# A change to a kernel

A Trainium2 kernel in raw Bass. Each change is traced through the code before it is run; then its result is given, and at the end why.

## The inputs

From the reference program:

~~~python
kernel_name = 'mk_pixart_seq_d1_seqx_r2_87c654'
~~~

The reference program's inputs, by name, type and shape:

~~~text
x: float32 [16, 224, 512]
cond_1024: float32 [16, 512]
ctx_1024: float32 [16, 750, 512]
L0_xcond_W_mod: float32 [512, 3072]
L0_xcond_b_mod: float32 [3072]
L0_xcond_W_qkv: float32 [512, 1536]
L0_xcond_b_qkv: float32 [1536]
L0_xcond_W_proj: float32 [512, 512]
L0_xcond_b_proj: float32 [512]
L0_xcond_W_qc: float32 [512, 512]
L0_xcond_b_qc: float32 [512]
L0_xcond_W_kvc: float32 [512, 1024]
L0_xcond_b_kvc: float32 [1024]
L0_xcond_W_cproj: float32 [512, 512]
L0_xcond_b_cproj: float32 [512]
L0_xcond_W_mlp1: float32 [512, 2048]
L0_xcond_b_mlp1: float32 [2048]
L0_xcond_W_mlp2: float32 [2048, 512]
L0_xcond_b_mlp2: float32 [512]
~~~

## The kernel

This version passes the check below. Parts that the changes do not touch are left out, as marked.

~~~python
from contextlib import ExitStack
import concourse.bass as bass
from concourse import mybir
ALU = mybir.AluOpType
ACT = mybir.ActivationFunctionType
F32 = mybir.dt.float32
F32R = mybir.dt.float32r
AX_X = mybir.AxisListType.X
P = 128
B, N, H = 16, 224, 512
S = 750
NH, HD = 16, 32
MLP = 4 * H
KC = H // P
HPG = P // HD
QT, QN = 2, N // 2
ST, SN = 6, S // 6
SHALF = (4 * SN, 2 * SN)
TERMS = 3
# ... lines 20 to 25 left out
class Batch:
# ... lines 27 to 29 left out
    def plus(self, d):
        return Batch(self.c + d, self.i)
    def index(self):
        return self.i * 2 + self.c
    def n(self, per, k):
        return self.i * (2 * per) + (self.c * per + k)
    def pair(self, per, k=0):
        return self.i * per + ((self.c // 2) * per + k)
def wait(eng, sem, value):
    if not (isinstance(value, int) and value <= 0):
        eng.wait_ge(sem, value)
# ... lines 41 to 48 left out
    def sb(name, shape, dt=F32):
        return ctx.enter_context(nc.sbuf_tensor(f"{phase}_{name}", shape, dt))
# ... lines 51 to 53 left out
    def sem(name):
        sems.append(nc.alloc_semaphore(f"{phase}_{name}"))
        return sems[-1]
# ... lines 57 to 61 left out
def self_phase(nc, x, cond_t, w_mod, b_mod, w_qkv, b_qkv_t, w_proj, b_proj, w_qc, b_qc_t, gates, x1, qc, mod_t,
               context, w_kvc, wqkv, wqkv_raw, wkv, wkv_raw, c_in, ident, neg_half, eps):
    with ExitStack() as ctx:
        sb, ps, sem = alloc(nc, ctx, "self")
        wproj = [sb(f"wproj_{s}", [P, KC, H], F32R) for s in "hl"]
        wqc_at = nc.sbuf_base
        wqc = [sb(f"wqc_{s}", [P, KC, H], F32R) for s in "hl"]
# ... lines 69 to 75 left out
        ROWS = TERMS * HD + 2
        xv = sb("xv", [P, KC, N])
        xT = [sb(f"xT_{s}", [P, KC, N], F32R) for s in "hl"]
# ... lines 79 to 82 left out
        yT = [sb(f"yT_{s}", [P, KC, N], F32R) for s in "hl"]
        oT_at = nc.sbuf_base
        oT = [sb(f"oT_{s}", [P, KC, N], F32R) for s in "hl"]
# ... lines 86 to 91 left out
        nat = [sb(f"nat_{s}", [P, KC, N], F32R) for s in "hl"]
        natq = [sb(f"natq_{s}", [P, KC, N], F32R) for s in "hl"]
        kst = sb("kst", [ROWS, 2, HPG, KC, N], F32R)
        qst_at = nc.sbuf_base
        qst = sb("qst", [ROWS, 2, HPG, KC, N], F32R)
# ... lines 97 to 101 left out
        nmax = sb("nmax", [QN, 2, QT, HPG])
        nsplit = sb("nsplit", [QN, 2, QT, 2, HPG], F32R)
        mrow = sb("mrow", [2 * HPG, N], F32R)
# ... lines 105 to 114 left out
        sc_ps = [ps(f"sc_ps{i}") for i in range(2)]
# ... lines 116 to 131 left out
        scored, maxed, m_h, m_l, m_ps, m_row, m_in = (sem(s) for s in ("scored", "maxed", "m_h", "m_l", "m_ps", "m_row", "m_in"))
        turned, exped, p_summed, constant = (sem(s) for s in ("turned", "exped", "p_summed", "constant"))
# ... lines 134 to 163 left out
        FILL = [[("c", 1, 1), ("k", 0, 0)], [("k", 0, 1)], [("k", 1, 0)], [("k", 1, 1), ("ty", 0, 0)],
# ... lines 165 to 190 left out
        def far(b):
            return b.c < B - 2
# ... lines 193 to 198 left out
        def late_group(b, h, att, prv):
            if h % HPG != (LAG + HPG) % HPG:
                return []
            g = (h - LAG - HPG) // HPG
            if g >= 0:
                return [(b, g)] if att else []
            return [(b.plus(-1), g + KC)] if prv else []
        @block.sync
        def _(sp):
# ... lines 208 to 210 left out
            def stack(b, low_done, src, dst, sems, terms):
                sp.wait_ge(low_done, b.n(2, 2))
                wait(sp, turned, b.n(NH, -NH))
                for j in range(HPG):
                    done = first_q[j] if sems is q_stacked and b.c == 0 else sems[b.par]
                    for r in range(TERMS):
                        sp.dma_start(dst[HD * r:HD * r + HD, b.par, j].bitcast(F32),
                                     src[terms[r]][HD * j:HD * j + HD].bitcast(F32)).then_inc(done, 16)
            def place_maxima(b, g):
                sp.wait_ge(m_row, b.n(KC, g + 1))
                sp.dma_start(qst[TERMS * HD:ROWS, b.par, :, g].bitcast(F32), mrow[:].bitcast(F32)).then_inc(m_in, 16)
# ... lines 222 to 318 left out
        def _(pe):
# ... lines 320 to 346 left out
            def score(b, h):
# ... lines 348 to 351 left out
                if h < HPG and b.c == 0:
                    pe.wait_ge(first_q[h], 16 * TERMS)
                wait(pe, maxed, b.n(NH, h - 1))
# ... lines 355 to 359 left out
            def turn_maxima(b, g, old):
                pe.wait_ge(m_l, b.n(KC, g + 1))
                if g == 0 and b.c > 0:
                    pe.wait_ge(m_row, b.n(KC, 0))
# ... lines 364 to 367 left out
                elif g == 3 and far(b):
                    pe.wait_ge(xT_v, b.plus(2).n(2, 2))
                else:
                    pe.wait_ge(m_row, b.n(KC, g))
                for t in range(QT):
                    last = pe.transpose(tx_ps[0:2 * HPG, t * QN:(t + 1) * QN], nsplit[:, g % 2, t].rearrange("p s j -> p (s j)").bitcast(F32),
                                        ident[0:QN, 0:QN])
                last.then_inc(m_ps, 1)
            def score_t(b, h):
                g, j = h // HPG, h % HPG
                if j == 0:
                    pe.wait_ge(m_in, b.n(16 * KC, 16 * (g + 1)))
# ... lines 380 to 384 left out
                for kt in range(QT):
                    last = pe.matmul(st_ps[h % 2][0:QN, kt * N:(kt + 1) * N], kst[:, b.par, j, g, kt * QN:(kt + 1) * QN],
                                     qst[:, b.par, j, g, :], start=True, stop=True)
                last.then_inc(turned, 1)
            def pv(b, g):
# ... lines 390 to 396 left out
                for kt in range(QT):
                    for j in range(HPG):
                        ch = g * P + j * HD
                        last = pe.matmul(or_ps[HD * j:HD * j + HD, 0:N], vt[:, b.par, kt, ch:ch + HD], prT[:, slot(g * HPG + j), kt],
                                         start=kt == 0, stop=kt == QT - 1)
                last.then_inc(pv_done, 1)
            def sums(b, g):
                pe.wait_ge(p_summed, b.n(NH, HPG * (g + 1)))
                for j in range(HPG):
                    last = pe.matmul(or_ps[HD * j:HD * j + HD, R0:R0 + N], ones[:], psum[:, slot(g * HPG + j)], start=True, stop=True)
                last.then_inc(sum_ps, 1)
            def fill(b, kind, c, part, o):
# ... lines 409 to 426 left out
            def turn_x(b, c, o):
# ... lines 428 to 431 left out
                else:
                    pe.wait_ge(m_row, b.n(KC, 3))
                trans(x_in, c, xhat1, o, xT_ps)
            def turn_y(b, c, o, att):
                if c == 1:
                    pe.wait_ge(yT_l, o.n(2, 1))
                elif att:
                    pe.wait_ge(m_row, b.n(KC, 1))
                else:
                    pe.wait_ge(m_row, B * KC)
# ... lines 442 to 451 left out
            def turn_rows(bank, src, done):
                for n in range(2):
                    for k in range(KC):
                        at = (n * KC + k) * B
                        last = pe.transpose(bank[:, at:at + B], src(n, k), ident[0:B, 0:B])
                last.then_inc(done, 1)
            def body(b, att, nxt, prv, old):
                for h in range(NH):
                    for o, l in late(b, h, att, prv):
                        score_t(o, l)
                    work = fills(b, h, "kqvpc")
                    for f in work[0:1]:
                        fill(b, *f)
# ... lines 465 to 470 left out
                    for f in work[1:]:
                        fill(b, *f)
# ... lines 473 to 475 left out
                    for o, g in late_group(b, h, att, prv):
# ... lines 477 to 498 left out
            keep_warm(pe, pj_ps[0], ident, 16)
            start = Batch(-1)
            for h in range(NH):
                for f in fills(start, h, "kqvpc"):
                    fill(start, *f)
# ... lines 504 to 509 left out
        def _(dve):
            def stats(b, src, ready, value, st, mv, s_stats, s_mv):
                for t in range(QT):
                    wait(dve, ready, value(t))
                    last = dve.bn_stats(st[:, t], src[:, t])
                last.then_inc(s_stats, 1)
                dve.wait_ge(s_stats, b.n(1, 1))
                dve.memset(turn[:], 0.0)
                for t in range(QT):
                    last = dve.bn_aggr(mv[:, t], st[:, t])
                last.then_inc(s_mv, 1)
            def neg_mean(b, mv, rs, nm, s_rstd, s_nmr):
                dve.wait_ge(s_rstd, b.n(1, 1))
                dve.scalar_tensor_tensor(out=nm[:], in0=mv[:, :, 0], scalar=-1.0, in1=rs[:], op0=ALU.mult, op1=ALU.mult).then_inc(s_nmr, 1)
# ... lines 524 to 533 left out
            def lows(b, c, high, low, bias, first_chunk, dst):
                dve.wait_ge(high, b.n(2, c + 1))
                for m in range(2):
                    last = dve.scalar_tensor_tensor(out=dst[1][:, 2 * c + m], in0=pj_ps[c][:, m * N:(m + 1) * N],
                                                    scalar=bias[:, first_chunk + m:first_chunk + m + 1],
                                                    in1=dst[0][:, 2 * c + m].bitcast(F32), op0=ALU.add, op1=ALU.subtract)
# ... lines 540 to 546 left out
            def low_o(b, g):
                dve.wait_ge(oT_h, b.n(KC, g + 1))
                dve.scalar_tensor_tensor(out=oT[1][:, g], in0=ou[:], scalar=bqkv[:, 2 * KC + g:2 * KC + g + 1],
                                         in1=oT[0][:, g].bitcast(F32), op0=ALU.add, op1=ALU.subtract).then_inc(oT_l, 1)
            def low_y(b, c):
                dve.wait_ge(yT_h, b.n(2, c + 1))
                dve.tensor_tensor(yT[1][:, 2 * c:2 * c + 2], tx_ps[:, 0:2 * N].rearrange("p (m n) -> p m n", m=2),
                                  yT[0][:, 2 * c:2 * c + 2].bitcast(F32), ALU.subtract).then_inc(yT_l, 1)
            def low_wkv(k):
                dve.wait_ge(wkv_h, k + 1)
                dve.tensor_tensor(wkv[1][:, k], wkv_raw[:, k], wkv[0][:, k].bitcast(F32), ALU.subtract).then_inc(wkv_l, 1)
# ... lines 558 to 569 left out
            def row_max(b, h):
                g, j = h // HPG, h % HPG
                dve.wait_ge(scored, b.n(NH, h + 1))
                dve.tensor_reduce(nmax[:, g % 2, :, j], sc_ps[h % 2][0:QN, 0:QT * N].rearrange("p (t k) -> p t k", t=QT), AX_X, ALU.max,
                                  negate=True).then_inc(maxed, 1)
            def split_maxima(b, g):
                dve.wait_ge(maxed, b.n(NH, HPG * (g + 1)))
                wait(dve, m_ps, b.n(KC, g - 1))
                dve.tensor_copy(nsplit[:, g % 2, :, 0], nmax[:, g % 2]).then_inc(m_h, 1)
                dve.wait_ge(m_h, b.n(KC, g + 1))
                dve.tensor_tensor(nsplit[:, g % 2, :, 1], nmax[:, g % 2], nsplit[:, g % 2, :, 0].bitcast(F32), ALU.subtract).then_inc(m_l, 1)
            def copy_maxima(b, g):
                dve.wait_ge(m_ps, b.n(KC, g + 1))
                wait(dve, m_in, b.n(16 * KC, 16 * g))
                dve.tensor_copy(mrow[:], tx_ps[0:2 * HPG, 0:N]).then_inc(m_row, 1)
            def normalize(b, g):
                dve.wait_ge(sum_ps, b.n(KC, g + 1))
                wait(dve, o_done, b.n(KC, g))
                dve.reciprocal(rb[:], or_ps[:, R0:R0 + N]).then_inc(inverted, 1)
                dve.wait_ge(pv_done, b.n(KC, g + 1))
                dve.wait_ge(inverted, b.n(KC, g + 1))
                dve.tensor_tensor(ou[:], or_ps[:, 0:N], rb[:], ALU.mult).then_inc(o_done, 1)
# ... lines 592 to 600 left out
            def body(b, att, nxt, prv, old):
                z, y2, far_b = b.plus(-1), b.plus(-2), b.plus(2)
                for h in range(NH):
                    if h % HPG == HPG - 1 and att:
                        copy_maxima(b, h // HPG)
                    for o, g in late_group(b, h - 2, att, prv):
                        normalize(o, g)
# ... lines 608 to 611 left out
                    if h % HPG == HPG - 2 and att:
                        split_maxima(b, h // HPG)
# ... lines 614 to 621 left out
                    if h in LOW_O and prv:
                        low_o(z, LOW_O[h])
                    if far(b) and h == 6:
                        stats(far_b, x_in, x_loaded, lambda t: far_b.n(16, 0), st1, mv1, stats1, mvs1)
                    if far(b) and h == 8:
                        neg_mean(far_b, mv1, rs1, nm1, rstd1, nmr1)
                    if prv and h == 15:
                        stats(z, y, summed, lambda t: z.n(2, t + 1), st2, mv2, stats2, mvs2)
                    if old and h == 0:
                        neg_mean(y2, mv2, rs2, nm2, rstd2, nmr2)
# ... lines 632 to 649 left out
            def low_w(i):
                raw, high, low, factor = CHUNKS[i]
                dve.wait_ge(w_h, i + 1)
                dve.scalar_tensor_tensor(out=low, in0=raw, scalar=factor, in1=high.bitcast(F32), op0=ALU.mult,
                                         op1=ALU.subtract).then_inc(w_l, 1)
# ... lines 655 to 686 left out
            stats(a, x_in, x_first, lambda t: 16, st1, mv1, stats1, mvs1)
            neg_mean(a, mv1, rs1, nm1, rstd1, nmr1)
            dve.memset(kst[TERMS * HD:ROWS, 0].bitcast(F32), 1.0).then_inc(even_ones, 1)
# ... lines 690 to 697 left out
            for c in range(2):
# ... lines 699 to 701 left out
                dve.tensor_tensor(xT[1][:, at], xv[:, at], xT[0][:, at].bitcast(F32), ALU.subtract).then_inc(xT_l, 1)
# ... lines 703 to 707 left out
            for h in range(NH):
# ... lines 709 to 715 left out
                if h == 1:
                    stats(a.plus(1), x_in, x_loaded, lambda t: 16, st1, mv1, stats1, mvs1)
                if h == 2:
                    neg_mean(a.plus(1), mv1, rs1, nm1, rstd1, nmr1)
# ... lines 720 to 727 left out
        def _(act):
# ... lines 729 to 751 left out
            def exps(b, h):
                g, j = h // HPG, h % HPG
                act.wait_ge(turned, b.n(NH, h + 1))
                wait(act, p_summed, b.n(NH, h - (HPG if j else 2 * HPG) + 1))
                wait(act, pv_done, b.n(KC, g if j else g - 1))
                act.activation(prT[:, slot(h)], st_ps[h % 2][0:QN, 0:QT * N].rearrange("p (k t) -> p k t", k=QT), ACT.Exp).then_inc(exped, 1)
# ... lines 758 to 766 left out
            def evict(kind, c, part, o):
# ... lines 768 to 773 left out
                if kind == "q" and part == 1:
                    for j in range(HPG) if c == 0 and o.c == 1 else ():
                        act.wait_ge(first_q[j], 16 * TERMS)
# ... lines 777 to 788 left out
            def body(b, att, nxt, prv, old):
                z, y2 = b.plus(-1), b.plus(-2)
                for h in range(NH):
                    for o, l in late(b, h, att, prv):
# ... lines 793 to 797 left out
                    if far(b) and h in (13, 14):
# ... lines 799 to 801 left out
                    if h in HIGH_O and prv:
                        high_o(z, HIGH_O[h])
                    if far(b) and h in (9, 10):
                        apply_ln(b.plus(2), h - 9, x_in, x_in, rs1, nm1, nmr1, xhat1)
                    for t in range(QT) if old and h == 1 else ():
# ... lines 807 to 822 left out
            for t in range(QT):
# ... lines 824 to 840 left out
        def _(pool):
            def rstd(b, mv, ve, rs, s_mv, s_ve, s_rstd):
                pool.wait_ge(s_mv, b.n(1, 1))
                pool.tensor_tensor(ve[:], mv[:, :, 1], eps[0:QN, 0:QT], ALU.add).then_inc(s_ve, 1)
                pool.wait_ge(s_ve, b.n(1, 1))
                pool.tensor_tensor(rs[:], ve[:], neg_half[0:QN, 0:QT], ALU.pow).then_inc(s_rstd, 1)
            def low_x(b, c):
                at = slice(2 * c, 2 * c + 2)
                pool.wait_ge(xT_h, b.n(2, c + 1))
                pool.tensor_tensor(xT[1][:, at], xv[:, at], xT[0][:, at].bitcast(F32), ALU.subtract).then_inc(xT_l, 1)
# ... lines 851 to 874 left out
            def body(b, att, nxt, prv, old):
                a, z, y2, far_b = b.plus(1), b.plus(-1), b.plus(-2), b.plus(2)
                for h in range(NH):
# ... lines 878 to 881 left out
                    for o, l in late(b, h, att, prv):
                        sum_p(o, l)
                    if h in (14, 15) and far(b):
# ... lines 885 to 889 left out
                    if h == 7 and far(b):
# ... lines 891 to 893 left out
                    if h in (12, 13) and prv:
# ... lines 895 to 897 left out
            pool.memset(ident[:], 0.0)
# ... lines 899 to 902 left out
            pool.affine_select(out=ident[:], in_=ident[:], compare_op=ALU.not_equal, fill=1.0, base=0,
# ... lines 904 to 907 left out
            pool.memset(kst[TERMS * HD:ROWS, 1].bitcast(F32), 1.0).then_inc(odd_ones, 1)
# ... lines 909 to 916 left out
def cross_phase(nc, ctx_in_dram, b_kvc_t, qc, o_dram, wkv, c_in, cT, nat, pieces, ident, neg_half, eps):
    with ExitStack() as ctx:
        sb, ps, sem = alloc(nc, ctx, "cross")
        ROWS = TERMS * HD + 2
        bkv = sb("bkv", [P, 2 * KC])
        kst = sb("kst", [ROWS, KC, HPG, S], F32R)
        qst = sb("qst", [ROWS, KC, HPG, N], F32R)
        vt = sb("vt", [SN, 2, ST, H])
        prT = sb("prT", [SN, HPG + 1, ST, N])
        ou = sb("ou", [P, 2, N])
# ... lines 927 to 936 stand in the diff
        mv = sb("mv", [SN, ST, 2])
        ve, rs, nm = sb("ve", [SN, ST]), sb("rs", [SN, ST]), sb("nm", [SN, ST])
        sc_ps = [ps(f"sc_ps{u}") for u in range(3)]
        even_ps = ps("even_ps")
        tr_ps = [ps(f"tr_ps{i}") for i in range(2)]
        odd_ps = ps("odd_ps")
# ... lines 943 to 949 left out
        cT_ps, cT_h, cT_l = sem("cT_ps"), sem("cT_h"), sem("cT_l")
        k_ps, k_h, k_l = sem("k_ps"), sem("k_h"), sem("k_l")
        v_ps, v_done = sem("v_ps"), sem("v_done")
# ... lines 953 to 959 stand in the diff
        STACK, QSTACK = 16 * HPG * TERMS, 16 * TERMS
        UNITS = (((0, 0, SHALF[0], 0),), ((1, 0, SHALF[0], 0),), ((0, SHALF[0], SHALF[1], 0), (1, SHALF[0], SHALF[1], SHALF[1])))
# ... lines 962 to 968 stand in the diff
        FIRST_TILES = {10: (0,), 11: (1, 2), 12: (3,), 13: (4, 5)}
        LAG = 6
        block = ctx.enter_context(nc.Block())
# ... lines 972 to 974 left out
        def far(b):
            return not (isinstance(b.i, int) and b.c > B - 3)
# ... lines 977 to 980 left out
        def fill_at(b, h, kinds):
            return [(f, b) for f in FILL[h] if f[0] in kinds and exists(b, f[0])]
        def evicted(b, fill):
            kind, *where = fill
            o = b.plus(OF[kind])
            if kind == "k":
# ... lines 987 to 992 stand in the diff
            return evicted(*mine[-1]) if mine else (v_done, ST)
        def bank_free(b, fill):
            i = ORDER.index(fill)
# ... lines 996 to 1005 stand in the diff
            return tr_ps[fill[1] % 2] if fill[0] == "c" else FIRST_BANKS[FIRST.index(fill) % len(FIRST_BANKS)]
        def first_free(i):
            i -= len(FIRST_BANKS)
# ... lines 1009 to 1016 left out
        def late(b, h, att, prv):
            if h >= LAG:
                return [(b, h - LAG)] if att else []
            return [(b.plus(-1), h - LAG + NH)] if prv else []
# ... lines 1021 to 1024 left out
        def late_group(b, h, att, prv):
            if h % HPG != (LAG + HPG) % HPG:
                return []
            g = (h - LAG - HPG) // HPG
            if g >= 0:
                return [(b, g)] if att else []
            return [(b.plus(-1), g + KC)] if prv else []
        @block.sync
        def _(sp):
            def load_c(b, t):
                wait(sp, cT_ps, b.n(ST, t + 1 - ST))
                src = ctx_in_dram[bass.ds(b.index(), 1), t * SN:(t + 1) * SN].rearrange("a p n -> (a p) n")
# ... lines 1037 to 1039 left out
            def load_q(b, g):
                wait(sp, st_ps, b.n(3 * NH, 3 * HPG * (g + 1) - 3 * NH))
                for r, s in enumerate((0, 0, 1)):
                    src = qc[bass.ds(b.index(), 1), s, g * P:(g + 1) * P].rearrange("a (j d) t -> d (a j) t", d=HD)
                    sp.dma_start(qst[HD * r:HD * r + HD, g].bitcast(F32), src).then_inc(q_stacked[g], 16)
            def stack_k(b, g):
                sp.wait_ge(k_l, b.n(2 * KC, 2 * g + 2))
                wait(sp, st_ps, b.n(3 * NH, 3 * HPG * (g + 1) - 3 * NH))
                for j in range(HPG):
                    for r, s in enumerate((0, 1, 0)):
                        sp.dma_start(kst[HD * r:HD * r + HD, g, j].bitcast(F32),
# ... lines 1051 to 1059 stand in the diff
                    sp.wait_ge(k_stacked[g], STACK * B)
                for i in some:
                    sp.dma_start(pieces[i][1], pieces[i][0]).then_inc(w_in[i], 16)
            def body(b, att, nxt, prv):
# ... lines 1064 to 1092 left out
        def _(pe):
            def fill_(body_b, fill, halves=(0, 1)):
                kind, *where = fill
                b = body_b.plus(OF[kind])
                if 0 in halves and body_b.c >= 0:
                    wait(pe, *bank_free(body_b, fill))
                    wait(pe, m_row, body_b.n(KC, turns_before(fill)))
                elif 0 in halves and kind != "c":
                    wait(pe, *first_free(FIRST.index(fill)))
                if kind == "c":
                    t, = where
                    wait(pe, chat, here(b).n(ST, t + 1))
                    if body_b.c < 0:
                        wait(pe, cT_l, b.n(ST, t - 1))
                    for k in range(KC):
                        last = pe.transpose(place(body_b, fill)[:, k * SN:(k + 1) * SN], c_in[:, t, k * P:(k + 1) * P], ident[0:SN, 0:SN])
                    last.then_inc(cT_ps, 1)
                if kind == "k":
                    g, half = where
                    if 0 in halves:
                        pe.wait_ge(cT_l, b.n(ST, ST if half else 4))
                    c0, cn = KHALVES[half]
                    for k in [k for k in range(KC) if k // 2 in halves]:
                        last = product(pe, place(body_b, fill)[:, 0:cn], tuple(w[:, k, g * P:(g + 1) * P] for w in wkv),
                                       tuple(c[:, k, c0:c0 + cn] for c in cT), k == 0, k == KC - 1)
                    if 1 in halves:
                        last.then_inc(k_ps, 1)
                if kind == "v":
                    t, = where
                    if 0 in halves:
                        pe.wait_ge(cT_l, b.n(ST, t + 1))
                    for k in [k for k in range(KC) if k // 2 in halves]:
                        last = product(pe, place(body_b, fill)[0:SN, 0:H], tuple(c[:, k, t * SN:(t + 1) * SN] for c in cT),
                                       tuple(w[:, k, H:2 * H] for w in wkv), k == 0, k == KC - 1)
# ... lines 1127 to 1137 stand in the diff
                    pe.wait_ge(k_stacked[g], b.n(STACK, STACK))
                    pe.wait_ge(q_stacked[g], b.n(QSTACK, QSTACK))
                wait(pe, maxed, b.n(NH * 3, h * 3 + u - 2))
                if b.c == 0 and h == 0:
                    pe.wait_ge(v_done, ST)
                for t, c0, cn, at in UNITS[u]:
                    last = pe.matmul(sc_ps[u][0:QN, at:at + cn], qst[0:TERMS * HD, g, j, t * QN:(t + 1) * QN],
                                     kst[0:TERMS * HD, g, j, c0:c0 + cn], start=True, stop=True)
                last.then_inc(scored[u], 1)
            def score_t(b, h, c):
                g, j = h // HPG, h % HPG
# ... lines 1149 to 1155 stand in the diff
                    last = pe.matmul(bank(h, c)[0:SN, m * N:(m + 1) * N], kst[:, g, j, kt * SN:(kt + 1) * SN],
                                     qst[:, g, j, :], start=True, stop=True)
                last.then_inc(st_ps, 1)
            def pv(b, g):
# ... lines 1160 to 1163 left out
                for kt in range(ST):
                    for j in range(HPG):
                        h = g * HPG + j
                        last = pe.matmul(or_ps[HD * j:HD * j + HD, 0:N], vt[:, b.par, kt, h * HD:h * HD + HD],
                                         prT[:, slot(h), kt], start=kt == 0, stop=kt == ST - 1)
                last.then_inc(pv_done, 1)
            def sums(b, g):
                pe.wait_ge(p_summed, b.n(NH, HPG * (g + 1)))
                for j in range(HPG):
                    last = pe.matmul(or_ps[HD * j:HD * j + HD, R0:R0 + N], ones[:], psum[:, slot(g * HPG + j)],
                                     start=True, stop=True)
                last.then_inc(sum_ps, 1)
            def whole_sums(g):
                for kt in range(ST):
                    for j in range(HPG):
                        last = pe.matmul(or_ps[HD * j:HD * j + HD, R0:R0 + N], ones[:], prT[:, slot(g * HPG + j), kt],
                                         start=kt == 0, stop=kt == ST - 1)
                last.then_inc(sum_ps, 1)
            def body(b, att, nxt, prv):
                a = b.plus(1)
                for h in range(NH):
                    for o, l in late(b, h, att, prv):
                        score_t(o, l, 0)
                    for f, o in fill_at(b, h, "kv"):
                        fill_(o, f, (0,))
                    for o, l in late(b, h, att, prv):
                        score_t(o, l, 1)
                    if h < NH - 1 and att:
                        score(b, h + 1, 0)
                    if h == NH - 1 and nxt:
# ... lines 1194 to 1199 stand in the diff
                        score_t(o, l, 2)
                    for u in (1, 2):
                        if h < NH - 1 and att:
                            score(b, h + 1, u)
                        if h == NH - 1 and nxt:
                            score(a, 0, u)
                    for o, g in late_group(b, h, att, prv):
                        pv(o, g)
                        if whole(o, g * HPG):
                            whole_sums(g)
# ... lines 1210 to 1216 stand in the diff
            for i, f in enumerate(FIRST):
                fill_(Batch(-1), f)
                for t in FIRST_TILES.get(i, ()):
                    fill_(Batch(-1), ("c", t))
# ... lines 1221 to 1224 left out
        def _(dve):
            def stats(b, t):
                wait(dve, c_loaded[t], b.n(16, 0))
                dve.bn_stats(st[:, t], c_in[:, t]).then_inc(stats_done, 1)
            def aggregate(b, half):
                at = range(3 * half, 3 * half + 3)
                dve.wait_ge(stats_done, here(b).n(ST, 3 * half + 3))
                dve.memset(turn[:], 0.0)
                for t in at:
                    last = dve.bn_aggr(mv[:, t], st[:, t])
                last.then_inc(mvs, 1)
            def neg_mean(b, half):
                dve.wait_ge(rstd, here(b).n(2, half + 1))
                at = slice(3 * half, 3 * half + 3)
                dve.scalar_tensor_tensor(out=nm[:, at], in0=mv[:, at, 0], scalar=-1.0, in1=rs[:, at], op0=ALU.mult, op1=ALU.mult).then_inc(nmr, 1)
            def low(b, fill):
                kind, *where = fill
                at_b, b = b, b.plus(OF[kind])
                if kind == "c":
# ... lines 1244 to 1246 left out
                    dve.tensor_tensor(cT[1][:, :, at], place(at_b, fill)[:, 0:KC * SN].rearrange("p (k n) -> p k n", k=KC),
                                      cT[0][:, :, at].bitcast(F32), ALU.subtract).then_inc(cT_l, 1)
                if kind == "k":
                    g, half = where
                    c0, cn = KHALVES[half]
                    dve.wait_ge(k_h, b.n(2 * KC, 2 * g + half + 1))
                    dve.scalar_tensor_tensor(out=nat[1][:, g, c0:c0 + cn], in0=place(at_b, fill)[:, 0:cn], scalar=bkv[:, g:g + 1],
                                             in1=nat[0][:, g, c0:c0 + cn].bitcast(F32), op0=ALU.add, op1=ALU.subtract).then_inc(k_l, 1)
            def row_max(b, h, u):
# ... lines 1256 to 1281 stand in the diff
                dve.reciprocal(rb[:], or_ps[:, R0:R0 + N]).then_inc(inverted, 1)
            def normalize(b, g):
                dve.wait_ge(pv_done, b.n(KC, g + 1))
                wait(dve, o_out[g % 2], b.n(32, 16 * (g // 2)))
                dve.wait_ge(inverted, b.n(KC, g + 1))
                dve.tensor_tensor(ou[:, g % 2], or_ps[:, 0:N], rb[:], ALU.mult).then_inc(o_done, 1)
            def body(b, att, nxt, prv):
                a = b.plus(1)
                for h in range(NH):
                    for u in range(3):
                        if h < NH - 1 and att:
                            row_max(b, h + 1, u)
# ... lines 1294 to 1318 stand in the diff
            dve.wait_ge(columns_in, 16)
            for i, f in enumerate(FIRST):
                low(Batch(-1), f)
                for t in {5: (0, 1), 6: (2, 3), 7: (4, 5)}.get(i, ()):
                    stats(Batch(1), t)
                if i in (6, 7):
                    aggregate(Batch(1), i - 6)
                if i in (8, 9):
                    neg_mean(Batch(1), i - 8)
# ... lines 1328 to 1333 left out
        def _(act):
# ... lines 1335 to 1338 left out
            def high(b, fill):
                kind, *where = fill
                at_b, b = b, b.plus(OF[kind])
                if kind == "c":
# ... lines 1343 to 1346 left out
                    act.copy(cT[0][:, :, t * SN:(t + 1) * SN], place(at_b, fill)[:, 0:KC * SN].rearrange("p (k n) -> p k n", k=KC)).then_inc(cT_h, 1)
                if kind == "k":
# ... lines 1349 to 1353 left out
                    act.activation(nat[0][:, g, c0:c0 + cn], place(at_b, fill)[:, 0:cn], ACT.Identity, bias=bkv[:, g:g + 1]).then_inc(k_h, 1)
                if kind == "v":
# ... lines 1356 to 1358 left out
                    act.copy(vt[:, b.par, t], place(at_b, fill)[0:SN, 0:H]).then_inc(v_done, 1)
# ... lines 1360 to 1366 left out
                    wait(act, p_summed, b.n(NH, h - (HPG if j else 2 * HPG) + 1))
                    wait(act, pv_done, b.n(KC, g if j else g - 1))
                act.activation(prT[:, slot(h), 2 * c:2 * c + 2], bank(h, c)[0:SN, 0:2 * N].rearrange("p (k t) -> p k t", k=2),
                               ACT.Exp).then_inc(exped, 1)
# ... lines 1371 to 1381 stand in the diff
                    if far(b) and 8 <= h < 8 + ST:
                        apply_ln(b.plus(2), h - 8)
            for t in range(ST):
# ... lines 1385 to 1394 left out
        def _(pool):
            def inverse_std(b, half):
                at = slice(3 * half, 3 * half + 3)
                pool.wait_ge(mvs, here(b).n(2, half + 1))
                pool.tensor_tensor(ve[:, at], mv[:, at, 1], eps[0:SN, 0:3], ALU.add).then_inc(vareps, 1)
                pool.wait_ge(vareps, here(b).n(2, half + 1))
                pool.tensor_tensor(rs[:, at], ve[:, at], neg_half[0:SN, 0:3], ALU.pow).then_inc(rstd, 1)
            def store(b, g):
                pool.wait_ge(o_done, b.n(KC, g + 1))
                pool.dma_start(o_dram[g * P:(g + 1) * P, bass.ds(b.index(), 1)].rearrange("p a t -> p (a t)"), ou[:, g % 2]).then_inc(o_out[g % 2], 16)
# ... lines 1405 to 1412 left out
                pool.wait_ge(pre_summed, b.n(2 * NH, 2 * h + 2))
                pool.tensor_tensor(psum[:, j], part[:, 0], part[:, 1], ALU.add).then_inc(p_summed, 1)
            def body(b, att, nxt, prv):
# ... lines 1416 to 1423 stand in the diff
            pool.memset(kst[TERMS * HD:ROWS].bitcast(F32), 1.0).then_inc(constant, 1)
            pool.wait_ge(constant, 2)
            for half in range(2):
                inverse_std(Batch(1), half)
# ... lines 1428 to 1430 left out
def mlp_phase(nc, x1, o_dram, b_vc_t, wcp, b_cproj, w1, b_mlp1_t, w_mlp2, b_mlp2, hT, hv, gates, out, mod_t, ident, neg_half, eps):
# ... lines 1432 to 1435 left out
    with ExitStack() as ctx:
        sb, ps, sem = alloc(nc, ctx, "mlp")
# ... lines 1438 to 1446 left out
        oT = [sb(f"oT_{s}", [P, KC, P], F32R) for s in "hl"]
# ... lines 1448 to 1451 left out
        xT = [sb(f"xT_{s}", [P, KC, GN], F32R) for s in "hl"]
# ... lines 1453 to 1483 left out
        def gate_count(n, t):
            return 16 * sum(len(segments(v)) for v in range((GT * n + t) % 2, GT * n + t + 1, 2))
# ... lines 1486 to 1546 left out
        def _(pe):
# ... lines 1548 to 1560 left out
            def first_trans(t):
                pe.wait_ge(xhat, t + 1)
                for k in range(KC):
                    last = pe.transpose(FIRST_TURN[t][:, k * P:(k + 1) * P], x2[:, GT + t, k * P:(k + 1) * P], ident[:])
                last.then_inc(xT_ps, 1)
            def trans_x(u):
                pe.wait_ge(xhat, u + 1)
                wait(pe, xv_done, u)
                for k in range(KC):
                    last = pe.transpose(t_ps[:, k * P:(k + 1) * P], x_in[:, k * P:(k + 1) * P], ident[:])
# ... lines 1571 to 1594 left out
            keep_warm(pe, t_ps, ident, 24)
# ... lines 1596 to 1599 left out
            keep_warm(pe, a_ps[0], ident, 28)
# ... lines 1601 to 1616 left out
        def _(dve):
            def low_w2(m):
                dve.wait_ge(w2_h, m + 1)
                dve.tensor_tensor(w2[1][:, m], w2_raw[:, m], w2[0][:, m].bitcast(F32), ALU.subtract).then_inc(w2_l, 1)
            def first_low_o(g):
                dve.wait_ge(oT_h, g + 1)
                dve.scalar_tensor_tensor(out=xT[1][:, g], in0=xv[:, g], scalar=bv[:, g:g + 1], in1=xT[0][:, g].bitcast(F32),
                                         op0=ALU.add, op1=ALU.subtract).then_inc(oT_l, 1)
# ... lines 1625 to 1631 left out
            def neg_mean(u):
                t = u % GT
                dve.wait_ge(rstd, u + 1)
                dve.scalar_tensor_tensor(out=nm[:, t:t + 1], in0=mv[:, t, 0:1], scalar=-1.0, in1=rs[:, t:t + 1], op0=ALU.mult,
                                         op1=ALU.mult).then_inc(nmr, 1)
# ... lines 1637 to 1640 left out
            def low_o(u):
                dve.wait_ge(oT_h, u + 1)
                for g in range(KC):
                    last = dve.scalar_tensor_tensor(out=oT[1][:, g], in0=o_in[:, g], scalar=bv[:, g:g + 1],
                                                    in1=oT[0][:, g].bitcast(F32), op0=ALU.add, op1=ALU.subtract)
                last.then_inc(oT_l, 1)
            def residual(u):
# ... lines 1648 to 1653 left out
                neg_mean(u)
# ... lines 1655 to 1664 left out
            def low_x(n):
                for k in range(KC):
                    dve.wait_ge(xT_h, KC * n + k + 1)
                    dve.tensor_tensor(xT[1][:, k], xv[:, k], xT[0][:, k].bitcast(F32), ALU.subtract).then_inc(xT_l, 1)
            def split_h(q):
# ... lines 1670 to 1674 left out
                dve.tensor_tensor(hT[1][:, q % GR], hv[:], hT[0][:, q % GR].bitcast(F32), ALU.subtract).then_inc(h_l, 1)
# ... lines 1676 to 1683 left out
            for t in range(GT):
                first_residual(t)
                statistics(t)
                if t > 0:
                    neg_mean(t - 1)
                if t > 1:
                    modulate(t - 2)
            neg_mean(GT - 1)
# ... lines 1692 to 1769 left out
        def _(pool):
# ... lines 1771 to 1777 left out
            def inverse_std(u):
                t = u % GT
                pool.wait_ge(mvs, u + 1)
                wait(pool, xhat, u + 1 - GT)
                pool.tensor_tensor(ve[:, t:t + 1], mv[:, t, 1:2], eps[:, 0:1], ALU.add).then_inc(vareps, 1)
                pool.wait_ge(vareps, u + 1)
                pool.tensor_tensor(rs[:, t:t + 1], ve[:, t:t + 1], neg_half[:, 0:1], ALU.pow).then_inc(rstd, 1)
# ... lines 1785 to 1796 left out
            for t in range(GT):
                inverse_std(t)
                pool.wait_ge(rstd, t + 1)
            for n in range(GROUPS):
                for c in range(MC):
# ... lines 1802 to 1804 left out
                    if u is not None:
                        bias_x(u)
                        inverse_std(u)
            finish(GROUPS - 1)
def build(nc, x, context, cond_t, w_mod, b_mod, w_qkv, b_qkv_t, w_proj, b_proj, w_qc, b_qc_t, w_kvc, b_kvc_t,
# ... lines 1810 to 1814 left out
    with ExitStack() as ctx:
        sb, ps, sem = alloc(nc, ctx, "shared")
        ident = sb("ident", [P, P])
# ... lines 1818 to 1826 left out
        wqkv = [view(f"self_wqkv_{s}", [P, KC, 3 * H], F32R, a, i * KC * 3 * H) for i, s in enumerate("hl")]
        wqkv_raw = view("self_wqkv_raw", [P, KC, 3 * H], F32, a, KC * 3 * H)
        wkv = [view(f"cross_wkv_{s}", [P, KC, 2 * H], F32R, a, i * KC * 2 * H) for i, s in enumerate("hl")]
        wkv_raw = view("cross_wkv_raw", [P, KC, 2 * H], F32, a, KC * 2 * H)
        c_in = view("cross_c_in", [SN, ST, H], F32, a, 2 * KC * 2 * H)
        wcp = [view(f"mlp_wcp_{s}", [P, KC, H], F32R, a, i * KC * H) for i, s in enumerate("hl")]
        wcp_raw = view("mlp_wcp_raw", [P, KC, H], F32, a, KC * H)
        w1_high = view("mlp_w1_h", [P, KC, MLP], F32R, a, 2 * KC * H)
        self_phase(nc, x, cond_t, w_mod, b_mod, w_qkv, b_qkv_t, w_proj, b_proj, w_qc, b_qc_t, gates, x1, qc, mod_t,
                   context, w_kvc, wqkv, wqkv_raw, wkv, wkv_raw, c_in, ident, neg_half, eps)
        b = place("place_b", 4 * KC * S)
        cT = [view(f"cross_cT_{s}", [P, KC, S], F32R, b, i * KC * S) for i, s in enumerate("hl")]
        nat = [view(f"cross_nat_{s}", [P, KC, S], F32R, b, (2 + i) * KC * S) for i, s in enumerate("hl")]
        w1 = [w1_high, view("mlp_w1_l", [P, KC, MLP], F32R, b, 0)]
        w1_raw = view("mlp_w1_raw", [P, KC, MLP], F32, b, 0)
        hT = [view(f"mlp_hT_{s}", [P, GR, GN], F32R, b, KC * MLP + i * GR * GN) for i, s in enumerate("hl")]
# ... lines 1843 to 1847 left out
        cross_phase(nc, context, b_kvc_t, qc, o_cross, wkv, c_in, cT, nat, pieces, ident, neg_half, eps)
        mlp_phase(nc, x1, o_cross, b_kvc_t[:, KC:2 * KC], wcp, b_cproj, w1, b_mlp1_t, w_mlp2, b_mlp2, hT, hv, gates, out,
                  mod_t[:, 2 * KC:4 * KC], ident, neg_half, eps)
# ... lines 1851 to 1871 left out
~~~

## The check

Each version is built for the chip and then run in the instruction-level simulator with its race detector on. The run must end, and the outputs must be finite and agree with the reference within bounds. A version can fail by a data race, a semaphore race, a deadlock, NaN or inf, wrong values, a read of memory that it has not written, or a refusal by the build. The simulator fills memory that was never written with NaN and refuses most reads of bytes that still belong to an earlier tile. The race detector takes semaphore waits and drains, with what follows from them, as order. Queue order serves between TensorE's matmuls and transposes, except in the row-tile case below; on another engine it does not order a compute instruction's write after an earlier compute instruction's read, whatever the distance. It also counts as data races, when nothing orders them, two engines on one PSUM bank and 32-partition quadrant, reads included; two matmuls from different row tiles of one tiling mode into one bank and quadrant; and two Pool instructions in which different Q7 cores both read or both write the same 16 partitions, the cores being counted from each operand's start partition. A wait on an engine's compute instruction covers its earlier compute instructions. Most reads of SBUF or PSUM bytes last written under another tensor's name are refused, padding included.

## Change 1, to the kernel above

~~~diff
--- before.py
+++ after.py
@@ -927,10 +927,9 @@
         part = sb("part", [SN, 2, N])
         psum = sb("psum", [SN, HPG + 1, N])
         ones = sb("ones", [SN, HD])
-        parts = sb("parts", [QN, 2, 2, QT, HPG])
-        nmax = sb("nmax", [QN, 2, QT, HPG])
-        nsplit = sb("nsplit", [QN, 2, QT, 2, HPG], F32R)
-        mrow = sb("mrow", [QT * 2 * HPG, QN], F32R)
+        parts = sb("parts", [QN, 2, HPG, QT, 2])
+        nmax = sb("nmax", [QN, 2, HPG * QT])
+        mrow = [sb(f"mrow_{s}", [HPG * QT, QN], F32R) for s in "hl"]
         rb = sb("rb", [P, N])
         st = sb("st", [SN, ST, 6])
         turn = sb("turn", [1, 1])
@@ -953,7 +952,7 @@
         k_stacked = [sem(f"k_stacked{g}") for g in range(KC)]
         q_stacked = [sem(f"q_stacked{g}") for g in range(KC)]
         scored = [sem(f"scored{u}") for u in range(3)]
-        maxed, m_least, m_ps, m_h, m_l, m_row, m_in = (sem(s) for s in ("maxed", "m_least", "m_ps", "m_h", "m_l", "m_row", "m_in"))
+        maxed, m_least, m_ps, m_h, m_row, m_in = (sem(s) for s in ("maxed", "m_least", "m_ps", "m_h", "m_row", "m_in"))
         st_ps, exped, pre_summed, p_summed, constant = (sem(s) for s in ("st_ps", "exped", "pre_summed", "p_summed", "constant"))
         pv_done, sum_ps, inverted, o_done = (sem(s) for s in ("pv_done", "sum_ps", "inverted", "o_done"))
         o_out = [sem(f"o_out{i}") for i in range(2)]
@@ -962,7 +961,7 @@
         KHALVES = ((0, 376), (376, S - 376))
         FILL = [[("k", 0, 0)], [("k", 0, 1)], [("k", 1, 0)], [("k", 1, 1)], [("k", 2, 0)], [("k", 2, 1)], [], [("v", 0)],
                 [("k", 3, 0)], [("v", 1)], [("k", 3, 1)], [("v", 2), ("c", 0)], [("v", 3), ("c", 1)], [("v", 4), ("c", 2)],
-                [("v", 5), ("c", 3)], [("c", 4), ("c", 5)]]
+                [("v", 5), ("c", 3), ("c", 4)], [("c", 5)]]
         ORDER = [f for step in FILL for f in step]
         FIRST = [("k", g, half) for g in range(KC) for half in range(2)] + [("v", t) for t in range(ST)]
         FIRST_BANKS = (even_ps, odd_ps, sc_ps[0])
@@ -987,6 +986,7 @@
                 return k_l, o.n(2 * KC, 2 * where[0] + where[1] + 1)
             return {"v": v_done, "c": cT_l}[kind], o.n(ST, where[0] + 1)
         TURN_BANK = (0, 1, 1, 0)
+        STATS_AT = (1, 2, 3, 6, 7, 9)
         def latest(b, parity, count):
             mine = [(b.plus(-1), f) for f in ORDER[parity::2] if b.c > 0 and exists(b.plus(-1), f[0])]
             mine += [(b, f) for f in ORDER[:count][parity::2] if exists(b, f[0])]
@@ -996,10 +996,10 @@
             return latest(b, i % 2, i)
         def turns_before(fill):
             step = [h for h in range(NH) if fill in FILL[h]][0]
-            return (step + 1) // HPG if fill[0] == "c" else step // HPG
+            return (step + 1) // HPG if fill[0] == "c" and step < NH - 1 else step // HPG
         def turn_bank_free(b, g):
             step = HPG * g + HPG - 1
-            return latest(b, TURN_BANK[g], sum(len(FILL[h]) for h in range(step)) + len([f for f in FILL[step] if f[0] != "c"]))
+            return latest(b, TURN_BANK[g], sum(len(FILL[h]) for h in range(step)) + len([f for f in FILL[step] if f[0] != "c" or step == NH - 1]))
         def place(b, fill):
             if b.c >= 0:
                 return (even_ps, odd_ps)[ORDER.index(fill) % 2]
@@ -1051,9 +1051,8 @@
                                      nat[s][HD * j:HD * j + HD, g].bitcast(F32)).then_inc(k_stacked[g], 16)
             def place_maxima(b, g):
                 sp.wait_ge(m_row, b.n(KC, g + 1))
-                for t in range(QT):
-                    sp.dma_start(qst[TERMS * HD:ROWS, g, :, t * QN:(t + 1) * QN].bitcast(F32),
-                                 mrow[2 * HPG * t:2 * HPG * (t + 1)].bitcast(F32)).then_inc(m_in, 16)
+                for s in range(2):
+                    sp.dma_start(qst[TERMS * HD + s:TERMS * HD + s + 1, g].bitcast(F32), mrow[s][:].bitcast(F32)).then_inc(m_in, 16)
             def load_pieces(some):
                 sp.wait_ge(v_ps, ST * B)
                 for g in range(3):
@@ -1127,11 +1126,10 @@
                     if 1 in halves:
                         last.then_inc(v_ps, 1)
             def turn_maxima(b, g):
-                pe.wait_ge(m_l, b.n(KC, g + 1))
+                pe.wait_ge(m_least, b.n(KC, g + 1))
                 wait(pe, m_row, b.n(KC, g))
                 pe.wait_ge(*turn_bank_free(b, g))
-                pe.transpose((even_ps, odd_ps)[TURN_BANK[g]][0:QT * 2 * HPG, 0:QN], nsplit[:, g % 2].rearrange("p t s j -> p (t s j)").bitcast(F32),
-                             ident[0:QN, 0:QN]).then_inc(m_ps, 1)
+                pe.transpose((even_ps, odd_ps)[TURN_BANK[g]][0:HPG * QT, 0:QN], nmax[:, g % 2], ident[0:QN, 0:QN]).then_inc(m_ps, 1)
             def score(b, h, u):
                 g, j = h // HPG, h % HPG
                 if j == 0 and u == 0:
@@ -1149,7 +1147,7 @@
                 if b.c == 0 and h == 0 and c == 0:
                     pe.wait_ge(constant, 2)
                 if j == 0 and c == 0:
-                    pe.wait_ge(m_in, b.n(16 * QT * KC, 16 * QT * (g + 1)))
+                    pe.wait_ge(m_in, b.n(32 * KC, 32 * (g + 1)))
                 wait(pe, exped, b.n(3 * NH, 3 * h + c - 1))
                 for m in range(2):
                     kt = 2 * c + m
@@ -1194,6 +1192,8 @@
                         score(a, 0, 0)
                     for f, o in fill_at(b, h, "kv"):
                         fill_(o, f, (1,))
+                    for f, o in fill_at(b, h, "c") if h == NH - 1 else ():
+                        fill_(o, f)
                     if h % HPG == HPG - 1 and att:
                         turn_maxima(b, h // HPG)
                     for o, l in late(b, h, att, prv):
@@ -1210,7 +1210,7 @@
                     for o, g in late_group(b, h - 1, att, prv):
                         if not whole(o, g * HPG):
                             sums(o, g)
-                    for f, o in fill_at(b, h, "c"):
+                    for f, o in fill_at(b, h, "c") if h < NH - 1 else ():
                         fill_(o, f)
             for t in range(ST):
                 fill_(Batch(-2), ("c", t))
@@ -1256,26 +1256,24 @@
                 g, j = h // HPG, h % HPG
                 dve.wait_ge(scored[u], b.n(NH, h + 1))
                 if u < QT:
-                    dve.tensor_reduce(parts[:, g % 2, 0, u, j:j + 1], sc_ps[u][0:QN, 0:SHALF[0]], AX_X, ALU.max, negate=True).then_inc(maxed, 1)
+                    dve.tensor_reduce(parts[:, g % 2, j, u, 0:1], sc_ps[u][0:QN, 0:SHALF[0]], AX_X, ALU.max, negate=True).then_inc(maxed, 1)
                 else:
-                    dve.tensor_reduce(parts[:, g % 2, 1, :, j], sc_ps[u][0:QN, 0:QT * SHALF[1]].rearrange("p (t k) -> p t k", t=QT), AX_X, ALU.max,
+                    dve.tensor_reduce(parts[:, g % 2, j, :, 1], sc_ps[u][0:QN, 0:QT * SHALF[1]].rearrange("p (t k) -> p t k", t=QT), AX_X, ALU.max,
                                       negate=True).then_inc(maxed, 1)
             def low_piece(i):
                 dve.wait_ge(w_h, i + 1)
                 dve.tensor_tensor(pieces[i][3], pieces[i][1], pieces[i][2].bitcast(F32), ALU.subtract).then_inc(w_l, 1)
+            def least(b, g):
+                dve.wait_ge(maxed, b.n(NH * 3, 3 * HPG * (g + 1)))
+                wait(dve, m_ps, b.n(KC, g - 1))
+                dve.tensor_reduce(nmax[:, g % 2], parts[:, g % 2].rearrange("p j t u -> p (j t) u"), AX_X, ALU.min).then_inc(m_least, 1)
             def split_maxima(b, g):
-                dve.wait_ge(maxed, b.n(NH * 3, 3 * HPG * (g + 1)))
-                dve.tensor_tensor(nmax[:, g % 2], parts[:, g % 2, 0], parts[:, g % 2, 1], ALU.min).then_inc(m_least, 1)
-                dve.wait_ge(m_least, b.n(KC, g + 1))
-                wait(dve, m_ps, b.n(KC, g - 1))
-                dve.tensor_copy(nsplit[:, g % 2, :, 0], nmax[:, g % 2]).then_inc(m_h, 1)
+                turned = (even_ps, odd_ps)[TURN_BANK[g]][0:HPG * QT, 0:QN]
+                dve.wait_ge(m_ps, b.n(KC, g + 1))
+                wait(dve, m_in, b.n(32 * KC, 32 * g))
+                dve.tensor_copy(mrow[0][:], turned).then_inc(m_h, 1)
                 dve.wait_ge(m_h, b.n(KC, g + 1))
-                dve.tensor_tensor(nsplit[:, g % 2, :, 1], nmax[:, g % 2], nsplit[:, g % 2, :, 0].bitcast(F32),
-                                  ALU.subtract).then_inc(m_l, 1)
-            def copy_maxima(b, g):
-                dve.wait_ge(m_ps, b.n(KC, g + 1))
-                wait(dve, m_in, b.n(16 * QT * KC, 16 * QT * g))
-                dve.tensor_copy(mrow[:], (even_ps, odd_ps)[TURN_BANK[g]][0:QT * 2 * HPG, 0:QN]).then_inc(m_row, 1)
+                dve.tensor_tensor(mrow[1][:], turned, mrow[0][:].bitcast(F32), ALU.subtract).then_inc(m_row, 1)
             def invert(b, g):
                 dve.wait_ge(sum_ps, b.n(KC, g + 1))
                 wait(dve, o_done, b.n(KC, g))
@@ -1294,25 +1292,25 @@
                         if h == NH - 1 and nxt:
                             row_max(a, 0, u)
                         if u == 0 and h % HPG == HPG - 1 and att:
-                            copy_maxima(b, h // HPG)
+                            split_maxima(b, h // HPG)
+                        for o, g in late_group(b, h - 3, att, prv) if u == 0 else ():
+                            normalize(o, g)
                     if h % HPG == HPG - 2 and att:
-                        split_maxima(b, h // HPG)
+                        least(b, h // HPG)
                     for f, o in fill_at(b, h, "kv"):
                         low(o, f)
                     for f, o in fill_at(b, h, "c"):
                         low(o, f)
                     for o, g in late_group(b, h - 2, att, prv):
                         invert(o, g)
-                    for o, g in late_group(b, h - 3, att, prv):
-                        normalize(o, g)
                     if due(b, h, 6) is not None:
                         low_piece(due(b, h, 6))
-                    if far(b) and 2 <= h < 2 + ST:
-                        stats(b.plus(2), h - 2)
-                    if far(b) and h in (5, 8):
-                        aggregate(b.plus(2), (h - 5) // 3)
-                    if far(b) and h in (7, 10):
-                        neg_mean(b.plus(2), (h - 7) // 3)
+                    if far(b) and h in STATS_AT:
+                        stats(b.plus(2), STATS_AT.index(h))
+                    if far(b) and h in (3, 9):
+                        aggregate(b.plus(2), h // 6)
+                    if far(b) and h in (6, 10):
+                        neg_mean(b.plus(2), h // 10)
             dve.memset(ones[:], 1.0).then_inc(constant, 1)
             for t in range(ST):
                 low(Batch(-2), ("c", t))
@@ -1371,11 +1369,11 @@
             def body(b, att, nxt, prv):
                 for h in range(NH):
                     for c in range(ST // 2):
-                        for f, o in fill_at(b, h, "kv") if c == 2 else ():
+                        for f, o in fill_at(b, h, "kv" if h < NH - 1 else "c") if c == 2 else ():
                             high(o, f)
                         for o, l in late(b, h, att, prv):
                             exps(o, l, c)
-                    for f, o in fill_at(b, h, "c"):
+                    for f, o in fill_at(b, h, "c") if h < NH - 1 else ():
                         high(o, f)
                     if due(b, h, 5) is not None:
                         high_piece(due(b, h, 5))
@@ -1416,8 +1414,8 @@
                 for h in range(NH):
                     for o, g in late_group(b, h - 3, att, prv):
                         store(o, g)
-                    if far(b) and h in (6, 9):
-                        inverse_std(b.plus(2), (h - 6) // 3)
+                    if far(b) and h in (4, 9):
+                        inverse_std(b.plus(2), h // 9)
                     for o, l in late(b, h, att, prv):
                         if not whole(o, l):
                             sum_p(o, l)
~~~

### Trace

1. The diff, in order.
 - `parts` becomes [QN,2,HPG,QT,2] and `nmax` [QN,2,8]; `nsplit` goes; `mrow` becomes two [8,112] F32R tensors.
 - Semaphore `m_l` goes.
 - FILL moves ("c",4) from step 15 to step 14; `STATS_AT` is new; `turns_before` and `turn_bank_free` treat step 15 specially.
 - `place_maxima` issues one DMA per row 96 and 97 of `qst`.
 - `turn_maxima` transposes `nmax` after `m_least`; `score_t` waits for 32(g+1).
 - PE runs step 15's c fill before the turn.
 - DVE: `row_max` indices change; `least` reduces; `split_maxima` splits out of PSUM; `normalize` moves earlier; stats, aggregate and neg_mean are rescheduled.
 - ACT evicts c5 before the third exps of step 15; Pool runs `inverse_std` at h 4 and 9.

2. Layout of the maxima. `row_max` writes `parts[:, g % 2, j, u, 0:1]` for u = 0 and 1, and `parts[:, g % 2, j, :, 1]` from unit 2, whose two 250-wide halves belong to t = 0 and 1. So all 16 entries of a slot are written. `least` takes the min over u into 8 columns in order (j t). The transpose gives row 2j+t by 112 columns. Read flat, that is j*224 + t*112 + q, which is `qst[96+s, g]` as [HPG, N]. Are the source [8,112] and destination [1,4,224] compatible? Both hold 896 elements, and passing DMAs already pair [2,4,224] with [8,224], so equal rank is not demanded. Flat order gives the right values; row 96 gets the high part and row 97 the low, both against ones in `kst`.

3. Operand legality. The transpose has `nmax` [112,8] and a [112,112] slice of `ident`, both F32, and writes [8,112] in one bank. The first DVE copy reads PSUM and writes SBUF. The subtract has one PSUM input and one SBUF input; the Trainium skill's PSUM page allows one tensor input from PSUM for VectorE. Both start at partition 0. `tensor_reduce` works along the free axis. Net SBUF growth is 448 - 128 = 320 bytes a partition, with `parts` and `nmax` unchanged in size; the full total cannot be formed.

4. `parts` reuse. The old code waited on `m_least` on DVE; that wait is gone. Does `row_max` of group g+2 overwrite `parts` while `least(b,g)` reads? For g = 0, `least` runs at h = 2. At h = 3 `split_maxima` waits `m_ps` >= 1, incremented by a transpose after PE's `m_least` >= 1. The first write of group 2 is at h = 7. DVE thus has a chain back to its own reduce. For g = 3 the same holds at h = 15, before the next batch's group 1 at its h = 3. Ordered by `m_ps`.

5. `nmax` and `mrow` reuse. `least(b,g)` waits `m_ps` >= g-1, which covers transpose g-2 on the same slot; at g = 0 of batch 1 that is 3, the previous group 2. `split_maxima` waits `m_in` >= 32g, both DMAs of group g-1, before writing either `mrow`. The subtract's read of `mrow[0]` precedes the next copy through m_row, the DMAs and m_in. Inside the split, `m_h` >= g+1 covers the write-then-read. `score_t` at 32(g+1) counts two DMAs of 16. No gap remains.

6. PSUM turn bank. `m_row` is now incremented by the second read, so every PE wait on `m_row` covers both reads. PE's transposes and next fills follow `m_row`.

7. ORDER with c4 moved. Flattened, the order is unchanged: c3 is 17, c4 is 18 (even bank), c5 is 19 (odd). c4 at step 14 waits for v5 (16) to be evicted and `m_row` for 15//4 = 3 turns. c5 at step 15 waits for c3's `cT_l` and 15//4 = 3 turns. Turn 3 uses bank 0; its count is 19 + 1 = 20, so the latest even fill is c4. Turn 3 therefore waits for DVE's c4 read. Next batch's k00 waits for c4 and all four turns, and k01 waits for c5. No bank clash.

8. Does step 15 deadlock? PE: score_t 0 and 1, score(a,0,0), c5, turn 3, score_t 2, scores 1 and 2. DVE: row_max(a,0,0), split 3, row_max 1 and 2, then low(c5). Turn 3 needs c4 lowered (DVE step 14) and `m_least` (step 14), not c5. c5 needs c3 lowered (step 14) and chat for tile 5, from ACT at h = 13. ACT does exps 0 and 1, high(c5), exps 2; PE issues c5 before score_t 2. No cycle. At other steps a turn waits only on lows of earlier steps: k10 at step 2 for turn 0, k21 at 5, k31 at 10. ACT's waits before overwriting `cT` are left out.

9. `normalize` moved. It runs at h = 1, 5, 9, 13, the split at 3, 7, 11, 15, so they never share a step. At h = 13, g = 0: pv was at step 10, sums at 11, invert at 12. `ou` is held by `o_out`, `rb` by `o_done`. Nothing it needs comes from later in the step.

10. Layer norm schedule. Stats tiles fall at h 1,2,3,6,7,9. Aggregate at h = 3 follows tile 2 (count 3); at h = 9 it follows tile 5 (count 6). Halves: 3//6 = 0, 9//6 = 1; neg_mean 6//10 = 0, 10//10 = 1; Pool 4//9 = 0, 9//9 = 1. Pool at 4 waits for DVE at 3, and DVE at 6 waits for Pool at 4; the second half goes 9, 9, 10. ACT's tiles begin at h = 8 and 11, after nmr. `turn`'s second memset follows neg_mean(0), whose `rstd` wait covers the first.

11. Could an earlier stats stall on its load? Tiles 0 to 2 are read one step sooner, and `load_c`'s place in the SP body is left out. Its printed wait, `cT_ps` of the previous use of that tile, is met by c fills of the preceding body. Tile 2 at h = 3 still comes after that step's split and lows, so a load queued behind place_maxima 0 would arrive. Tiles 0 and 1 cannot be settled further.

12. Weighing. No certain fault appears. The riskiest new access is DVE's rewrite of `parts` without its old `m_least` wait, closed by `dve.wait_ge(m_ps, b.n(KC, g + 1))`. The residual doubts are the reshaped DMA and the unseen load order on SP. The version is expected to pass.

Verdict before the run: it passes the check (chance of passing: 83 in 100).

### Result

The version passed the check. It also gave the right result on a Trainium2 chip.

## Why change 1 passed

A near version deadlocked:

~~~text
DeadlockException: Deadlock detected!
simulate(): machine quiescent with 6 timeline(s) still parked — deadlock:
  Core 0: PE waits for DVE, DVE waits for PE.
  Core 0: PE is stuck at I-16143 (EventSemaphore, just before kernel.py:1107): cross_m_row (Sem158) is 3 and must be >= 4. DVE I-26166 (TensorTensor, kernel.py:1276) would add 1, but comes 2 instructions after I-26163, where DVE is stuck; 60 more instructions would add to it.
[cut]
~~~

From that version to this one:

~~~diff
--- before.py
+++ after.py
@@ -997,8 +997,8 @@
         def turns_before(fill):
             step = [h for h in range(NH) if fill in FILL[h]][0]
-            return (step + 1) // HPG if fill[0] == "c" else step // HPG
+            return (step + 1) // HPG if fill[0] == "c" and step < NH - 1 else step // HPG
         def turn_bank_free(b, g):
             step = HPG * g + HPG - 1
-            return latest(b, TURN_BANK[g], sum(len(FILL[h]) for h in range(step)) + len([f for f in FILL[step] if f[0] != "c"]))
+            return latest(b, TURN_BANK[g], sum(len(FILL[h]) for h in range(step)) + len([f for f in FILL[step] if f[0] != "c" or step == NH - 1]))
         def place(b, fill):
             if b.c >= 0:
@@ -1370,9 +1370,9 @@
                 for h in range(NH):
                     for c in range(ST // 2):
-                        for f, o in fill_at(b, h, "kv") if c == 2 else ():
+                        for f, o in fill_at(b, h, "kv" if h < NH - 1 else "c") if c == 2 else ():
                             high(o, f)
                         for o, l in late(b, h, att, prv):
                             exps(o, l, c)
-                    for f, o in fill_at(b, h, "c"):
+                    for f, o in fill_at(b, h, "c") if h < NH - 1 else ():
                         high(o, f)
                     if due(b, h, 5) is not None:
~~~

The risky place is step 15, where the change moves `fill_(o, f)` for ("c", 5) ahead of `turn_maxima(b, h // HPG)` on PE. Before filling, PE executes `wait(pe, m_row, body_b.n(KC, turns_before(fill)))`. With the passing line, `... and step < NH - 1 else step // HPG` gives 15 // 4 = 3 for this fill. That is the number of turns issued before it, so turn 3 can follow.

The near version kept `(step + 1) // HPG` for every c fill, which gives 16 // 4 = 4. `m_row` reaches 4 only through the subtract in `split_maxima(b, 3)`, which first waits for `m_ps` >= 4. That increment comes from the turn-3 transpose, which stands behind the fill on PE.

The message fits: PE is stuck with `cross_m_row` at 3, needing 4, and the TensorTensor that would raise it lies behind DVE's own stuck instruction, likely the `m_ps` wait.

The edit of `turn_bank_free` in the same hunk changes nothing here: counts 19 and 20 both give c4, index 18, as the latest even fill.

The deciding rule comes from the code: a wait may count only increments that need nothing later on the waiting queue. The message confirms it for the near version.

The changed kernel passed both the simulator and the chip.

The trace in hindsight. The forecast was right. Steps 7 and 8 decided it: step 7 gives c5 "15//4 = 3 turns", and step 8 lists c5 before turn 3 and finds no cycle. That is the line whose older form deadlocked. 

Step 12 named the rewrite of `parts` as the riskiest access rather than this wait, though its closing line holds. The pass settles the doubts about the reshaped DMA and about the earlier stats loads, the latter resting in step 11 on the left-out SP body. Step 8 rested on left-out lines for ACT's waits in evicting c tiles.

To carry over. When a fill is moved ahead of another instruction on the same engine, recompute every count it waits for, and check that no increment in that count depends on the instruction now behind it.
